# A change to a kernel

A Trainium2 kernel in raw Bass. Each change is traced through the code before it is run; then its result is given, and at the end why.

## The inputs

From the reference program:

~~~python
kernel_name = 'mk_recurrent_d2_jaxref_r8_2ba5a2'
~~~

The reference program's inputs, by name, type and shape:

~~~text
L0_attn_x: float32 [2, 1024, 128]
L0_attn_Wq: float32 [128, 128]
L0_attn_bq: float32 [128]
L0_attn_Wk: float32 [128, 128]
L0_attn_bk: float32 [128]
L0_attn_Wv: float32 [128, 128]
L0_attn_bv: float32 [128]
L0_attn_Wp: float32 [128, 128]
L0_attn_bp: float32 [128]
L0_attn_bias_table: float32 [249, 16]
L0_attn_temperature: float32 [1]
L0_ffn_router_w: float32 [8, 128]
L0_ffn_expert_bias: float32 [8]
L0_ffn_w1: float32 [8, 256, 128]
L0_ffn_w3: float32 [8, 256, 128]
L0_ffn_w2: float32 [8, 128, 256]
L0_ffn_sw1: float32 [2, 256, 128]
L0_ffn_sw3: float32 [2, 256, 128]
L0_ffn_sw2: float32 [2, 128, 256]
L1_attn_W_Q: float32 [128, 128]
L1_attn_W_K: float32 [128, 128]
L1_attn_W_V: float32 [128, 128]
L1_attn_W_O: float32 [128, 128]
L1_ffn_ln1_w: float32 [128]
L1_ffn_ln1_b: float32 [128]
L1_ffn_ln2_w: float32 [128]
L1_ffn_ln2_b: float32 [128]
L1_ffn_smha_sim: float32 [128, 8]
L1_ffn_smha_gates: float32 [8]
L1_ffn_q_proj: float32 [8, 128, 128]
L1_ffn_k_proj: float32 [8, 128, 128]
L1_ffn_v_proj: float32 [8, 128, 128]
L1_ffn_o_proj: float32 [8, 128, 128]
L1_ffn_moe_sim: float32 [128, 8]
L1_ffn_moe_gates: float32 [8]
L1_ffn_w1: float32 [8, 128, 128]
L1_ffn_w2: float32 [8, 128, 128]
~~~

## The kernel

This version passes the check below. Parts that the changes do not touch are left out, as marked.

~~~python
import math
from contextlib import ExitStack
import concourse.bass as bass
from concourse import mybir
F32 = mybir.dt.float32
BF16 = mybir.dt.bfloat16
ALU = mybir.AluOpType
ACT = mybir.ActivationFunctionType
AX = mybir.AxisListType
P = 128
C = 128
BATCH, SEQ = 2, 1024
TOK = BATCH * SEQ
NT = TOK // P
NC = TOK // 512
HEADS, HD = 16, 8
HG = 4
NG = HEADS // HG
GROUPS = BATCH * NG
KT = SEQ // P
PARTS = 3
STACK = PARTS * PARTS * HD
HID = 256
EXP = 8
FFN_SEQ = EXP + 2
REL = 249
DREV = 384
NEG = -1.0e30
LN_EPS = 1e-5
class Chain:
    def __init__(self, eng, sem):
        self.eng, self.sem, self.n, self.term = eng, sem, 0, 0
    def link(self, ins):
        self.n += 1
        ins.then_inc(self.sem, 1)
        self.eng.wait_ge(self.sem, self.term + self.n)
    def enter(self, it, per):
        self.start, self.per, self.term = self.n, per, it * per
    def leave(self, iters):
        assert self.n - self.start == self.per, (self.n - self.start, self.per)
        self.n, self.term = self.start + self.per * iters, 0
def t_steps(layer):
    if layer == 0:
        return [(h, k, 0) for h in range(2) for k in range(KT)]
    return [(h, k, max(0, k - 4 * h) * P) for h in range(2) for k in range(4 * h + 4)]
def s_units(layer):
    order = list(range(2, KT)) + [0, 1]
    return [(j, q, SEQ if layer == 0 else (q + 1) * P) for q in order for j in range(HG)]
def ring_plan(layer, carry, s_phase, t_phase):
    steps = t_steps(layer)
    n = len(steps)
    plan = [[] for _ in range(n)]
    first_of_half1 = next(i for i, s in enumerate(steps) if s[0] == 1)
    if carry:
        plan[1].append(("R", 1))
    if t_phase:
        plan[first_of_half1 + 1].append(("R", 0))
    if s_phase:
        units = s_units(layer)
        span = n - 2 if t_phase else n
        total, done, at = sum(u[2] for u in units), 0, 0
        for u in units:
            while at < span - 1 and done >= total * (at + 1) / span:
                at += 1
            plan[at].append(("S", u))
            done += u[2]
        plan[span - 1].append(("M",))
    return plan
def block_net(nc, a, out):
    ctx = ExitStack()
    with ctx:
        def sb(name, shape, dt=F32):
            return ctx.enter_context(nc.sbuf_tensor(name, shape, dt))
        def sem(name):
            return ctx.enter_context(nc.semaphore(name))
        def dram(name, shape, dt):
            return nc.dram_tensor(name, shape, dt).ap()
        q_dram = [dram(f"q_dram{l}", (GROUPS, HG, PARTS + 2, HD, SEQ), BF16) for l in range(2)]
        k_dram = [dram(f"k_dram{l}", (GROUPS, HG, PARTS, HD, SEQ), BF16) for l in range(2)]
        drev_dram = dram("drev_dram", (GROUPS, HG, PARTS, DREV), BF16)
        comb_dram = [dram(f"comb_dram{n}", (P, P), F32) for n in range(3)]
        PS = ctx.enter_context(nc.psum_tensor("PS", [P, 8 * 512], F32))
        def bank(n, lo=0, hi=512):
            return PS[:, n * 512 + lo:n * 512 + hi]
        xT = sb("xT", [P, TOK])
# ... lines 86 to 96 left out
        wk = sb("wk", [P, 2, C])
        wv = sb("wv", [P, 2, C])
        wo = sb("wo", [P, 2, NG, C])
        router = sb("router", [P, 3, EXP])
        simsq = sb("simsq", [P, 2, EXP])
        cols = sb("cols", [P, 10])
        bvb = sb("bvb", [P, C])
        erow = sb("erow", [P, 3, EXP])
        small = sb("small", [P, 10, NT])
        gl = sb("gl", [P, 3, 160])
        combT = sb("combT", [P, P])
        mx = sb("mx", [P, HG * KT])
        mres = sb("mres", [HG * KT, P])
        mrow = sb("mrow", [HG * KT, PARTS, P], BF16)
        fw = sb("fw", [P, 6 * 1024])
        arena = sb("arena", [P, 144 * 256])
        def at(kib, size):
            return arena[:, kib * 256:(kib + size) * 256]
        def bf(kib, size):
            return at(kib, size).bitcast(BF16)
        stack = {n: bf(k, 16).rearrange("p (s j t) -> p s j t", s=2, j=HG)
                 for n, k in (("Sq", 0), ("Sk", 16), ("Tq", 32), ("Tk", 48))}
        V = at(64, 8).rearrange("p (g k c) -> p g k c", g=GROUPS, k=KT)
        sT1 = at(64, 8)
        Vst = at(72, 8).rearrange("p (s k j c) -> p s k j c", s=2, k=KT, j=HG)
        Pr = at(80, 16).rearrange("p (s q) -> p s q", s=8)
        Osb = at(96, 4).rearrange("p (s q) -> p s q", s=2)
        OT = at(100, 32).rearrange("p (g q) -> p g q", g=GROUPS)
# ... lines 125 to 153 left out
        PT = at(128, 16).rearrange("p (k q) -> p k q", k=KT)
# ... lines 155 to 171 left out
        hi_done, rest_done, mid_done, split_done = sem("hi_done"), sem("rest_done"), sem("mid_done"), sem("split_done")
        qk_stored = [sem(f"qk_stored{l}") for l in range(2)]
        drev_ready, drev_stored = sem("drev_ready"), sem("drev_stored")
        lg_ps, gx_ready, ge_ready, comb_ready, cb_ps, cb_ev = (sem(n) for n in (
            "lg_ps", "gx_ready", "ge_ready", "comb_ready", "cb_ps", "cb_ev"))
        comb_stored = sem("comb_stored")
        sq_ready, gate_exp, gneg = sem("sq_ready"), sem("gate_exp"), sem("gneg")
        f_w = [sem(f"f_w{s}") for s in range(2)]
        f_c = [sem(f"f_c{s}") for s in range(2)]
        h_ps, a_made, g_made, y_done, y_ev = (sem(n) for n in ("h_ps", "a_made", "g_made", "y_done", "y_ev"))
        att = [{n: sem(f"{n}{l}") for n in (
            "ones_set", "s_ld0", "s_ld1", "t_ld0", "t_ld1", "h_ld0", "h_ld1", "m_ld",
            "ring_full", "ring_free", "st_ps", "e_done", "av_done", "o_ev", "m_ready", "ot_done", "v_staged", "pj_ps", "pj_ev")}
            for l in range(2)]
        rw_in, rw2_in = sem("rw_in"), sem("rw2_in")
        x_made, x_used, x_ev, vt_ps, vt_ev = (sem(n) for n in ("x_made", "x_used", "x_ev", "vt_ps", "vt_ev"))
        s1_ps, s1_max, s1_exp, s1_p, pt_ps, pt_ev, o1_ps, o1_ev = (sem(n) for n in (
            "s1_ps", "s1_max", "s1_exp", "s1_p", "pt_ps", "pt_ev", "o1_ps", "o1_ev"))
        ox_made, ox_used, hs_ev = sem("ox_made"), sem("ox_used"), sem("hs_ev")
        i_ps, i_gelu, i_g, i_used, moe_ps, moe_ev = (sem(n) for n in ("i_ps", "i_gelu", "i_g", "i_used", "moe_ps", "moe_ev"))
        fin_silu, fin_x, fin_ps, fin_ev, stored = (sem(n) for n in ("fin_silu", "fin_x", "fin_ps", "fin_ev", "stored"))
        W_LOADS = 28
        NS = [len(t_steps(l)) for l in range(2)]
        UNITS = len(s_units(0)) + 1
        def ring_base(G):
            return UNITS if isinstance(G, int) and G == 0 else (G - 1) * (UNITS + 2) + (2 * UNITS + 1)
        def ring_after_s(G):
            return UNITS if isinstance(G, int) and G == 0 else (G - 1) * (UNITS + 2) + (2 * UNITS + 1)
        def groups(eng, body, chain=None, per=0):
            body(0, 0, False, True)
            with eng.Fori(0, 3) as it:
                if chain:
                    chain.enter(it, per)
                body(it * 2 + 1, 1, True, True)
                body(it * 2 + 2, 0, True, True)
            if chain:
                chain.leave(3)
            body(GROUPS - 1, 1, True, False)
        block = ctx.enter_context(nc.Block())
        @block.sync
        def _(sp):
# ... lines 213 to 217 left out
            for l in range(2):
                for dst, src in ((wq, ("L0_attn_Wq", "L1_WQT")), (wk, ("L0_attn_Wk", "L1_WKT")), (wv, ("L0_attn_Wv", "L1_WVT"))):
                    sp.dma_start(dst[:, l, :], a[src[l]]).then_inc(w_in, 16)
                    n += 1
                w_v = a[("L0_attn_Wp", "L1_WOT")[l]].rearrange("(g j d) c -> j d g c", g=NG, j=HG)
                for j in range(HG):
                    sp.dma_start(wo[32 * j:32 * j + HD, l, :, :], w_v[j]).then_inc(w_in, 16)
                    n += 1
            for k, name in enumerate(("router_T", "L1_ffn_smha_sim", "L1_ffn_moe_sim")):
# ... lines 227 to 242 left out
            def store_qk(l):
                for which, sp32, dr, order in ((0, qsp, q_dram[l], (0, 1, 2, 0, 1)), (1, ksp, k_dram[l], (0, 1, 2))):
                    sp.wait_ge(split_done, 2 * l + which + 1)
                    for n_, part in enumerate(order):
                        for b in range(BATCH):
                            dst = dr[b * NG:(b + 1) * NG, :, n_, :, :].rearrange("g j d t -> (g j) d t")
                            sp.dma_start(dst, sp32[:, part, b * SEQ:(b + 1) * SEQ]).then_inc(qk_stored[l], 16)
            def load_stack(l, which, G, parity):
                ld = att[l][f"{which.lower()}_ld{parity}"]
                for j in range(HG):
                    for name, dr, np_, step in (("q", q_dram[l], PARTS + 2, 1), ("k", k_dram[l], PARTS, 0)):
                        src = bass.AP(tensor=dr.tensor, offset=G * (HG * np_ * HD * SEQ) + j * np_ * HD * SEQ,
                                      ap=[[step * HD * SEQ, PARTS], [SEQ, PARTS * HD], [1, SEQ]])
                        sp.dma_start(stack[which + name][0:STACK, parity, j, :], src).then_inc(ld, 16)
            def load_bias(G, parity):
                for j in range(HG):
                    src = bass.AP(tensor=drev_dram.tensor, offset=G * (HG * PARTS * DREV) + j * PARTS * DREV,
                                  ap=[[1, P], [DREV, PARTS], [1, 256]])
                    sp.dma_start(Hst[:, parity, j, :, :], src).then_inc(att[0][f"h_ld{parity}"], 16)
            def load_max(l, G, parity):
                A = att[l]
                sp.wait_ge(A["m_ready"], G + 1)
                for part in range(PARTS):
                    dst = stack["Tq"][STACK + part:STACK + part + 1, parity, :, :].rearrange("p j (q t) -> p (j q) t", t=P)
                    sp.dma_start(dst, mrow[:, part, :]).then_inc(A["m_ld"], 16)
            def attention_loads(l):
                A = att[l]
# ... lines 270 to 272 left out
                    sp.wait_ge(drev_stored, 16 * PARTS * BATCH)
                load_stack(l, "S", 0, 0)
                if l == 0:
                    load_bias(0, 0)
                load_stack(l, "T", 0, 0)
                load_stack(l, "S", 1, 1)
                if l == 0:
                    load_bias(1, 1)
                load_stack(l, "T", 1, 1)
            def attention_feed(l):
                A = att[l]
                NSJ = NS[l] * HG
                def feed(G, parity, first, s_next, t_next):
                    load_max(l, G, parity)
                    if not first and t_next:
                        sp.wait_ge(A["st_ps"], G * NSJ)
                        if l == 0:
                            load_bias(G + 1, 1 - parity)
                    if s_next:
                        sp.wait_ge(A["ring_full"], ring_after_s(G))
                        load_stack(l, "S", G + 2, parity)
                    if not first and t_next:
                        load_stack(l, "T", G + 1, 1 - parity)
                feed(0, 0, True, True, False)
                with sp.Fori(0, 2) as it:
                    feed(it * 2 + 1, 1, False, True, True)
                    feed(it * 2 + 2, 0, False, True, True)
                feed(5, 1, False, True, True)
                feed(6, 0, False, False, True)
                feed(7, 1, False, False, False)
            store_qk(0)
            sp.wait_ge(drev_ready, 1)
            for part in range(PARTS):
                for b in range(BATCH):
                    dst = drev_dram[b * NG:(b + 1) * NG, :, part, :].rearrange("g j n -> (g j) n")
                    sp.dma_start(dst, dpart[:, part, :]).then_inc(drev_stored, 16)
            sp.wait_ge(cb_ev, 1)
            sp.dma_start(comb_dram[0], combT[:, :]).then_inc(comb_stored, 16)
            sp.wait_ge(comb_stored, 16)
            sp.wait_ge(qk_stored[0], 16 * 16)
            comb_rows = comb_dram[0].rearrange("(e t) k -> e (t k)", e=EXP)
            def load_gate(e, slot):
                sp.dma_start(cwb[:, slot, :], comb_rows[e].partition_broadcast(P)).then_inc(f_c[slot], 16)
            load_gate(0, 1)
            def next_expert(n, slot, routed):
                sp.wait_ge(y_done, n * 8 + 8)
                sp.dma_start(fw0[:, slot, 0:768], a["ffn_w"][n + 2]).then_inc(f_w[slot], 16)
                if routed:
                    load_gate(n + 1, slot)
# ... lines 322 to 337 left out
            sp.wait_ge(comb_stored, 32)
            sp.wait_ge(att[1]["pj_ev"], NC)
            rows = comb_dram[1].rearrange("(e t) k -> e (t k)", e=EXP)
            for e in range(EXP):
# ... lines 342 to 354 left out
        def _(pool):
# ... lines 356 to 375 left out
            def attention(l):
                A = att[l]
                if l == 0:
                    pool.wait_ge(split_done, 2)
                    pool.wait_ge(cb_ev, 1)
                else:
                    pool.wait_ge(cb_ev, 2)
                pool.wait_ge(v_ev, 4 * (l + 1))
                own.link(g.memset(Vst[:, :, :, :, :], 0.0))
                own.link(g.memset(Vst[:, :, :, :, HD:HD + 1], 1.0))
                g.memset(stack["Tk"][64:96, :, :, :], 1.0).then_inc(A["ones_set"], 1)
                pool.wait_ge(A["ones_set"], 1)
                def stage(G, parity, carry, s_phase):
                    if carry:
                        pool.wait_ge(A["av_done"], (G - 1) * NS[l])
                    src = V[:, G, :, :].rearrange("p k (j c) -> p k j c", j=HG)
                    g.tensor_copy(Vst[:, parity, :, :, 0:HD], src).then_inc(A["v_staged"], 1)
                groups(pool, stage)
            attention(0)
            attention(1)
        @block.scalar
        def _(act):
            s = nc.scalar
            def copies(first, dst, count_from):
                for c in range(NC):
                    act.wait_ge(tr_ps, count_from + c + 1)
                    s.activation(dst(c), bank(first + c), ACT.Copy).then_inc(tr_ev, 1)
            def split_hi(l):
                for n, (src, dst) in enumerate(((q32, qsp), (k32, ksp))):
                    act.wait_ge(q_ev if n == 0 else k_ev, 4 * (l + 1))
                    s.activation(dst[:, 0, :], src, ACT.Copy).then_inc(hi_done, 1)
                for n, (src, dst) in enumerate(((q32, qsp), (k32, ksp))):
                    act.wait_ge(rest_done, 2 * l + n + 1)
                    s.activation(dst[:, 1, :], src, ACT.Copy).then_inc(mid_done, 1)
            def gate_exps(n):
                act.wait_ge(gx_ready, n)
                s.activation(gated[:, :, :], gated[:, :, :], ACT.Exp).then_inc(ge_ready, 1)
            def attention(l):
                A = att[l]
                steps = t_steps(l)
                n_exp = len(steps) * HG
                def evac(G, half):
                    if half == 0:
                        act.wait_ge(A["av_done"], G * len(steps) + sum(1 for x in steps if x[0] == 0))
                    else:
                        act.wait_ge(A["av_done"], (G + 1) * len(steps))
                    s.activation(Osb[:, half, :], bank(7), ACT.Copy).then_inc(A["o_ev"], 1)
                def body(G, parity, carry, s_phase):
                    first_of_half1 = next(i for i, x in enumerate(steps) if x[0] == 1)
                    for i, (h, kt, off) in enumerate(steps):
                        for j in range(HG):
                            m = HG * i + j
                            act.wait_ge(A["st_ps"], G * n_exp + m + 1)
                            if i >= 2:
                                act.wait_ge(A["av_done"], G * len(steps) + i - 1)
                            elif carry:
                                act.wait_ge(A["av_done"], G * len(steps) + i - 1)
                            w = 512 - off
                            s.activation(Pr[:, m % 8, 0:w], bank(4 + m % 3, 0, w), ACT.Exp).then_inc(A["e_done"], 1)
                        if i == 0 and carry:
                            act.wait_ge(A["ring_free"], ring_base(G))
                            evac(G - 1, 1)
                        if i == first_of_half1:
                            if carry:
                                act.wait_ge(A["ring_free"], ring_base(G))
                            evac(G, 0)
                groups(act, body)
                act.wait_ge(A["ring_free"], ring_base(GROUPS - 1) + 2)
                evac(GROUPS - 1, 1)
            def root_var(n):
                act.wait_ge(var_ready, n)
                s.activation(small[:, 2, :], small[:, 1, :], ACT.Sqrt).then_inc(rstd_ready, 1)
            def root_squares(n):
                act.wait_ge(ss_ready, n)
                s.activation(gl[:, n, 128:152], gl[:, n, 128:152], ACT.Sqrt).then_inc(norm_ready, 1)
# ... lines 451 to 460 left out
            s.activation(gl[:, 0, 0:2 * EXP], erow[:, 1:3, :].rearrange("p a e -> p (a e)"), ACT.Exp, scale=-1.0).then_inc(gate_exp, 1)
            def silu_units(n_term, base):
                for u in range(8):
                    act.wait_ge(h_ps, n_term + base + u + 1)
                    if not (isinstance(n_term, int) and base + u < 2):
                        act.wait_ge(g_made, n_term + base + u - 1)
                    s.activation(fa[:, u % 2, :], bank(2 * (u % 2)), ACT.Silu).then_inc(a_made, 1)
            silu_units(0, 0)
# ... lines 469 to 492 left out
            for c in range(NC):
                act.wait_ge(att[1]["pj_ps"], c + 1)
                if c == 0:
                    act.wait_ge(att[1]["v_staged"], GROUPS)
                s.activation(sT1[:, 512 * c:512 * (c + 1)], bank(c), ACT.Copy).then_inc(att[1]["pj_ev"], 1)
            with act.Fori(0, BATCH) as b:
                act.wait_ge(x_used, b * EXP + EXP)
# ... lines 500 to 534 left out
        def _(dve):
            own = Chain(dve, dve_own)
            v = nc.vector
            mean, var, rs, dd = small[:, 0, :], small[:, 1, :], small[:, 2, :], small[:, 3, :]
            def layer_norm(n, src, dst, ready=None):
                for t in range(NT):
                    if ready and t % 4 == 0:
# ... lines 542 to 557 left out
            def split_rest(l):
                for n, (src, dst) in enumerate(((q32, qsp), (k32, ksp))):
                    dve.wait_ge(hi_done, 2 * l + n + 1)
                    v.tensor_tensor(src, src, dst[:, 0, :], ALU.subtract).then_inc(rest_done, 1)
                for n, (src, dst) in enumerate(((q32, qsp), (k32, ksp))):
                    dve.wait_ge(mid_done, 2 * l + n + 1)
                    v.tensor_tensor(dst[:, 2, :], src, dst[:, 1, :], ALU.subtract).then_inc(split_done, 1)
            def per_token(x):
                return x.unsqueeze(2).to_broadcast([P, NT, EXP])
            def per_expert(x):
                return x.unsqueeze(1).to_broadcast([P, NT, EXP])
            def gate(n):
# ... lines 570 to 593 left out
                v.tensor_tensor(comb[:, :, :].rearrange("p e t -> p t e"), gated[:, :, :], per_token(small[:, 9, :]),
                                ALU.mult).then_inc(comb_ready, 1)
                dve.wait_ge(cb_ps, n + 1)
                v.tensor_copy(combT[:, :], bank((1, 5, 5)[n], 0, P)).then_inc(cb_ev, 1)
            def gate_logits(n):
                dve.wait_ge(lg_ps, n + 1)
                v.tensor_copy(gl[:, n, 0:152], bank(4, 0, 152)).then_inc(ss_ready, 1)
                dve.wait_ge(norm_ready, n)
                own.link(v.tensor_scalar(gl[:, n, 128:152], gl[:, n, 128:152], 1e-12, None, ALU.max))
                own.link(v.reciprocal(gl[:, n, 128:152], gl[:, n, 128:152]))
                raw = gl[:, n, 0:128].rearrange("p (t e) -> p t e", e=EXP)
                own.link(v.tensor_tensor(lg[:, :, :], raw, per_token(gl[:, n, 128:144]), ALU.mult))
                own.link(v.tensor_tensor(lg[:, :, :], lg[:, :, :], per_expert(gl[:, n, 144:152]), ALU.mult))
                own.link(v.tensor_tensor(lg[:, :, :], lg[:, :, :], per_expert(erow[:, n, :]), ALU.subtract))
            def attention(l):
                A = att[l]
                def unit(U, parity, what):
                    dve.wait_ge(A["ring_full"], U + 1)
                    lo = 1024 * parity
                    if what[0] == "S":
                        j, q, w = what[1]
                        v.reduce_max(mx[:, j * KT + q:j * KT + q + 1], PS[:, lo:lo + w], axis=AX.X).then_inc(A["ring_free"], 1)
                    elif what[0] == "R":
                        G, half = what[1]
                        dst = OT[:, G, 512 * half:512 * (half + 1)]
                        v.reciprocal(dst, PS[:, lo:lo + 512]).then_inc(A["ring_free"], 1)
                        dve.wait_ge(A["ring_free"], U + 1)
                        v.tensor_tensor(dst, dst, Osb[:, half, :], ALU.mult).then_inc(A["ot_done"], 1)
                    else:
                        G = what[1]
                        n = HG * KT
                        src = PS[0:n, lo:lo + P]
                        if not (isinstance(G, int) and G == 0):
                            dve.wait_ge(A["m_ld"], G * 48)
                        own.link(v.tensor_scalar(mrow[:, 0, :], src, -1.0, None, ALU.mult))
                        v.scalar_tensor_tensor(mres[:, :], src, -1.0, mrow[:, 0, :], ALU.mult, ALU.subtract).then_inc(A["ring_free"], 1)
                        dve.wait_ge(A["ring_free"], U + 1)
                        own.link(v.tensor_copy(mrow[:, 1, :], mres[:, :]))
                        v.tensor_tensor(mrow[:, 2, :], mres[:, :], mrow[:, 1, :], ALU.subtract).then_inc(A["m_ready"], 1)
                def units(G, U, parity, plan):
                    n = 0
                    for step in plan:
                        for what in step:
                            if what[0] == "R":
                                what = ("R", (G - 1 if what[1] else G, what[1]))
                            if what[0] == "M":
                                what = ("M", G + 1)
                            unit(U + n, (parity + n) % 2, what)
                            n += 1
                def body(G, parity, carry, s_phase):
                    base = ring_base(G)
                    base_parity = ring_base(2 - parity if carry else 0) % 2
                    units(G, base, base_parity, ring_plan(l, carry, s_phase, True))
                units(-1, 0, 0, ring_plan(l, False, True, False))
                groups(dve, body, own, 4)
                last = ring_base(GROUPS - 1) + 2
                unit(last, last % 2, ("R", (GROUPS - 1, 1)))
            def x_ready(c):
                dve.wait_ge(x_in[c], 16)
            layer_norm(1, xtok, ztok, x_ready)
            dve.wait_ge(w_in, 16 * (W_LOADS + 1))
            own.link(v.tensor_scalar(qscale, temp, 0.1, 10.0, ALU.max, ALU.min))
            own.link(v.tensor_scalar(qscale, qscale, math.sqrt(C), None, ALU.mult))
            own.link(v.reciprocal(qscale, qscale))
            for c in range(NC):
                dve.wait_ge(q_ps, c + 1)
                v.tensor_scalar(q32[:, 512 * c:512 * (c + 1)], bank(4 + c), bq, qscale, ALU.add, ALU.mult).then_inc(q_ev, 1)
            def values(l, first):
                for c in range(NC):
                    dve.wait_ge(v_ps, 4 * l + c + 1)
                    b, k0 = c // 2, 4 * (c % 2)
                    dst = V[:, b * NG:(b + 1) * NG, k0:k0 + 4, :].rearrange("p g k c -> p k g c")
                    src = bank(first + c).rearrange("p (k g c) -> p k g c", k=4, g=NG)
                    if l == 0:
                        bias = bvb[:, :].rearrange("p (g c) -> p g c", g=NG).unsqueeze(1).to_broadcast([P, 4, NG, 32])
                        v.tensor_tensor(dst, src, bias, ALU.add).then_inc(v_ev, 1)
                    else:
                        v.tensor_copy(dst, src).then_inc(v_ev, 1)
            values(0, 4)
            split_rest(0)
# ... lines 674 to 688 left out
            own.link(v.reciprocal(erow[:, 1:3, :].rearrange("p a e -> p (a e)"), gl[:, 0, 0:2 * EXP]))
            v.tensor_tensor(simsq[:, :, :], router[:, 1:3, :], router[:, 1:3, :], ALU.mult).then_inc(gneg, 1)
            def ffn_units(n_term, base, slot, routed):
                for u in range(8):
                    U = base + u
# ... lines 694 to 712 left out
            for c in range(NC):
                dve.wait_ge(att[0]["pj_ps"], c + 1)
                part = slice(512 * c, 512 * (c + 1))
                dve.wait_ge(y_ev, c + 1)
                own.link(v.scalar_tensor_tensor(n1T[:, part], bank(c), bp, n1T[:, part], ALU.add, ALU.mult))
                v.tensor_tensor(xT[:, part], xT[:, part], n1T[:, part], ALU.add).then_inc(att[0]["pj_ev"], 1)
            layer_norm(2, xtok, ztok, lambda c: dve.wait_ge(tr_ev, 8 + c + 1))
            dve.wait_ge(z_ready, 8)
            layer_norm(3, ztok, zz)
            for c in range(NC):
                dve.wait_ge(q_ps, 4 + c + 1)
                v.tensor_scalar(q32[:, 512 * c:512 * (c + 1)], bank(c), 1.0 / math.sqrt(HD), None, ALU.mult).then_inc(q_ev, 1)
            values(1, 0)
            split_rest(1)
            gate_logits(1)
            gate(1)
            attention(1)
            dve.wait_ge(att[1]["pj_ev"], NC)
            dve.wait_ge(rw_in, 16 * EXP)
            with dve.Fori(0, BATCH) as b:
# ... lines 733 to 760 left out
                for e in range(EXP):
                    if e == 0:
                        dve.wait_ge(o1_ev, b * 2 + 2)
                    if e >= 2:
                        dve.wait_ge(ox_used, b * EXP + e - 1)
                    v.tensor_tensor(Xe[:, e % 2, :], attnT[:, tok], rwb[:, e, tok], ALU.mult).then_inc(ox_made, 1)
                dve.wait_ge(ox_used, b * EXP + EXP)
                for c in range(2):
# ... lines 769 to 775 left out
            with dve.Fori(0, BATCH) as b:
                for u in range(2 * EXP):
                    e, c = u // 2, u % 2
                    dve.wait_ge(i_gelu, b * 16 + u + 1)
                    if u >= 4:
                        dve.wait_ge(i_used, b * 16 + u - 3)
                    v.tensor_tensor(gg[:, u % 4, :], ga[:, u % 4, :], rwb[:, e, bass.ds(b * SEQ + 512 * c, 512)], ALU.mult).then_inc(i_g, 1)
                dve.wait_ge(i_used, b * 16 + 16)
                for c in range(2):
# ... lines 785 to 792 left out
        def _(pe):
            def mm(out_, lhsT, rhs, start=True, stop=True):
                return nc.tensor.matmul(out_, lhsT, rhs, start=start, stop=stop)
            def transposes(src, first, ready):
                for c in range(NC):
                    ready(c)
                    for k in range(4):
                        ins = nc.tensor.transpose(bank(first + c, P * k, P * (k + 1)), src(4 * c + k), ident[:, :])
                    ins.then_inc(tr_ps, 1)
            def project(l, w, first, done, ready):
                for c in range(NC):
                    ready(c)
                    mm(bank(first + c), w[:, l, :], xnT[:, 512 * c:512 * (c + 1)]).then_inc(done, 1)
            def project_v(l, first, ready):
                for c in range(NC):
                    ready(c)
                    for k in range(4):
                        t = 4 * c + k
                        ins = mm(bank(first + c, P * k, P * (k + 1)), xnT[:, t * P:(t + 1) * P], wv[:, l, :])
                    ins.then_inc(v_ps, 1)
            def comb_T(n, b_):
                pe.wait_ge(comb_ready, n + 1)
                nc.tensor.transpose(bank(b_, 0, P), comb[:, :, :].rearrange("p e t -> p (e t)"), ident[:, :]).then_inc(cb_ps, 1)
            def gate_products(n, srcT):
                pe.wait_ge(sq_ready, n)
                pe.wait_ge(gneg, 1)
                sq = zz.rearrange("p t c -> p (t c)")
                for t in range(NT):
                    mm(bank(4, 8 * t, 8 * t + 8), srcT[:, t * P:(t + 1) * P], router[:, n, :])
                    mm(bank(4, 128 + t, 129 + t), sq[:, t * P:(t + 1) * P], ones[:, 0:1])
                mm(bank(4, 144, 152), ones[:, :], simsq[:, n - 1, :]).then_inc(lg_ps, 1)
            def attention(l):
                A = att[l]
# ... lines 826 to 828 left out
                def s_unit(U, parity, j, q, w, slot):
                    lo = 1024 * parity
                    queries = stack["Sq"][0:STACK, slot, j, q * P:(q + 1) * P]
                    for k0 in range(0, w, 512):
                        k1 = min(w, k0 + 512)
                        extra = []
                        if l == 0 and q < 2 and k0 == 512:
                            h0 = 256 if q == 0 else 384
                            extra = [(h0, flip[:, :], Hst[:, slot, j, part, 0:512 - h0]) for part in range(PARTS)]
                        if l == 1 and k1 == w:
                            extra = [(k1 - k0 - P, identb[:, :], mask_qk[:, :])]
                        ins = mm(PS[:, lo + k0:lo + k1], queries, stack["Sk"][0:STACK, slot, j, k0:k1], stop=not extra)
                        for n, (c0, lhsT, rhs) in enumerate(extra):
                            ins = mm(PS[:, lo + k0 + c0:lo + k1], lhsT, rhs, start=False, stop=n == len(extra) - 1)
                    ins.then_inc(A["ring_full"], 1)
                def unit(U, parity, what, slot):
                    if not (isinstance(U, int) and U < 2):
                        pe.wait_ge(A["ring_free"], U - 1)
                    if what[0] == "S":
                        s_unit(U, parity, *what[1], slot)
                    elif what[0] == "R":
                        G, half = what[1]
                        pe.wait_ge(A["o_ev"], G * 2 + half + 1)
                        mm(PS[:, 1024 * parity:1024 * parity + 512], sel[:, :], Osb[:, half, :]).then_inc(A["ring_full"], 1)
                    else:
                        pe.wait_ge(A["ring_free"], U)
                        nc.tensor.transpose(PS[0:HG * KT, 1024 * parity:1024 * parity + P], mx[:, :], ident[:, :])\
                            .then_inc(A["ring_full"], 1)
                def st_step(G, i, parity, carry):
                    h, kt, off = steps[i]
                    for j in range(HG):
                        m = HG * i + j
                        if m >= 3:
                            pe.wait_ge(A["e_done"], G * n_st + m - 2)
                        elif carry:
                            pe.wait_ge(A["e_done"], G * n_st)
                        w = 512 - off
                        q0 = 512 * h + off
                        dst = bank(4 + m % 3, 0, w)
                        extra = []
                        if l == 0 and h == 0 and kt == KT - 2:
                            extra = [(0, Hst[:, parity, j, part, 0:P], flip[:, :]) for part in range(PARTS)]
                        if l == 0 and h == 0 and kt == KT - 1:
                            extra = [(q * P, Hst[:, parity, j, part, P * (1 - q):P * (2 - q)], flip[:, :])
                                     for q in range(2) for part in range(PARTS)]
                        if l == 1 and kt * P == q0:
                            extra = [(0, identb[:, :], mask_kq[:, :])]
                        ins = mm(dst, stack["Tk"][0:STACK + PARTS, parity, j, kt * P:(kt + 1) * P],
                                 stack["Tq"][0:STACK + PARTS, parity, j, q0:q0 + w], stop=not extra)
                        for n, (c0, lhsT, rhs) in enumerate(extra):
                            ins = mm(bank(4 + m % 3, c0, c0 + P), lhsT, rhs, start=False, stop=n == len(extra) - 1)
                        ins.then_inc(A["st_ps"], 1)
                def av_step(G, i, parity):
                    h, kt, off = steps[i]
                    pe.wait_ge(A["e_done"], G * n_st + HG * (i + 1))
                    if i == 0:
                        pe.wait_ge(A["v_staged"], G + 1)
                        if not (isinstance(G, int) and G == 0):
                            pe.wait_ge(A["o_ev"], G * 2)
                    if i == half0:
                        pe.wait_ge(A["o_ev"], G * 2 + 1)
                    last = i + 1 == len(steps) or steps[i + 1][0] != h
                    for j in range(HG):
                        ins = mm(PS[32 * j:32 * (j + 1), 7 * 512 + off:8 * 512], Vst[:, parity, kt, j, :],
                                 Pr[:, (HG * i + j) % 8, 0:512 - off], start=kt == 0, stop=last)
                    ins.then_inc(A["av_done"], 1)
                def body(G, parity, carry, s_phase):
                    plan = ring_plan(l, carry, s_phase, True)
                    U = 0
                    base = ring_base(G)
                    base_parity = ring_base(2 - parity if carry else 0) % 2
                    for i in range(len(steps)):
                        if i == 0:
                            wait_loads("t", G, parity)
                            pe.wait_ge(A["m_ld"], G * 48 + 48)
                            if s_phase:
                                wait_loads("s", G + 1, 1 - parity)
                                if l == 0:
                                    wait_bias(G + 1, 1 - parity)
                        st_step(G, i, parity, carry)
                        for what in plan[i]:
                            if what[0] == "R":
                                what = ("R", (G - 1 if what[1] else G, what[1]))
                            unit(base + U, (base_parity + U) % 2, what, 1 - parity)
                            U += 1
                        if i == 0 and carry:
                            av_step(G - 1, len(steps) - 1, 1 - parity)
                        if i > 0:
                            av_step(G, i - 1, parity)
                def wait_loads(which, G, parity):
                    pe.wait_ge(A[f"{which}_ld{parity}"], (G - parity) * 64 + 128)
                def wait_bias(G, parity):
                    pe.wait_ge(A[f"h_ld{parity}"], (G - parity) * 32 + 64)
                wait_loads("s", 0, 0)
                if l == 0:
                    wait_bias(0, 0)
                U = 0
                for step in ring_plan(l, False, True, False):
                    for what in step:
                        unit(U, U % 2, what, 0)
                        U += 1
                groups(pe, body)
                av_step(GROUPS - 1, len(steps) - 1, 1)
                last = ring_base(GROUPS - 1) + 2
                unit(last, last % 2, ("R", (GROUPS - 1, 1)), 0)
                pe.wait_ge(A["ot_done"], 2 * GROUPS)
                for c in range(NC):
                    for g in range(NG):
                        ins = mm(bank(c), wo[:, l, g, :], OT[:, (c // 2) * NG + g, 512 * (c % 2):512 * (c % 2 + 1)],
                                 start=g == 0, stop=g == NG - 1)
                    ins.then_inc(A["pj_ps"], 1)
            pe.wait_ge(const_done, 1)
            transposes(lambda t: xtok[:, t, :], 4, lambda c: pe.wait_ge(x_in[c], 16))
            transposes(lambda t: ztok[:, t, :], 0, lambda c: pe.wait_ge(z_ready, c + 1))
            pe.wait_ge(w_in, 16 * (W_LOADS + 1))
            project(0, wq, 4, q_ps, lambda c: pe.wait_ge(tr_ev, 4 + c + 1))
            project(0, wk, 0, k_ps, lambda c: None)
            project_v(0, 4, lambda c: pe.wait_ge(q_ev, c + 1))
# ... lines 947 to 951 left out
            def up(n_term, U, u, slot, ready):
                if u == 0:
                    pe.wait_ge(f_w[slot], ready)
                if not (isinstance(n_term, int) and U < 2):
                    pe.wait_ge(g_made, n_term + U - 1)
                x = xnT[:, 512 * (u // 2):512 * (u // 2 + 1)]
                w0 = 128 * (u % 2)
                mm(bank(2 * (u % 2)), fw0[:, slot, w0:w0 + 128], x)
                mm(bank(2 * (u % 2) + 1), fw0[:, slot, 256 + w0:256 + w0 + 128], x).then_inc(h_ps, 1)
            def down(n_term, U, u, slot, first, last):
                pe.wait_ge(g_made, n_term + U + 1)
                w0 = 512 + 128 * (u % 2)
                mm(bank(4 + u // 2), fw0[:, slot, w0:w0 + 128], fg[:, u % 4, :], start=first and u % 2 == 0,
                   stop=last and u % 2 == 1).then_inc(y_done, 1)
            def expert(n_term, base, slot, ready, first=False, last=False, carry=False, flush=True):
                for u in range(8):
                    if u >= 2:
                        down(n_term, base + u - 2, u - 2, slot, first, last)
                    elif carry:
                        down(n_term, base + u - 2, 6 + u, 1 - slot, False, False)
                    up(n_term, base + u, u, slot, ready)
                if flush:
                    down(n_term, base + 6, 6, slot, first, last)
                    down(n_term, base + 7, 7, slot, first, last)
# ... lines 976 to 984 left out
            attention(0)
            transposes(lambda t: xT[:, t * P:(t + 1) * P], 4, lambda c: pe.wait_ge(att[0]["pj_ev"], c + 1))
            transposes(lambda t: ztok[:, t, :], 0, lambda c: pe.wait_ge(z_ready, 4 + c + 1))
            transposes(lambda t: zz[:, t, :], 4, lambda c: pe.wait_ge(z_ready, 8 + c + 1))
# ... lines 989 to 997 left out
            pe.wait_ge(fw_in, 16 * 6)
            pe.wait_ge(att[1]["pj_ev"], NC)
            with pe.Fori(0, BATCH) as b:
                for e in range(EXP):
# ... lines 1002 to 1012 left out
                def scores(qt):
                    w = (qt + 1) * P
                    if qt >= 2:
                        pe.wait_ge(s1_p, b * KT + qt - 1)
                    lo = 1024 * (qt % 2)
                    for k0 in range(0, w, 512):
                        k1 = min(w, k0 + 512)
                        ins = mm(PS[:, lo + k0:lo + k1], qT[:, qt * P:(qt + 1) * P], kT[:, k0:k1], stop=k1 != w)
                    ins = mm(PS[:, lo + w - P:lo + w], identb[:, :], mask_qk[:, :], start=False)
                    ins.then_inc(s1_ps, 1)
                def p_transposes(qt):
                    pe.wait_ge(s1_p, b * KT + qt + 1)
                    if qt:
                        pe.wait_ge(pt_ev, b * KT + qt)
                    for k in range(qt + 1):
                        ins = nc.tensor.transpose(PS[:, 2048 + k * P:2048 + (k + 1) * P], P1[:, qt % 2, k * P:(k + 1) * P], ident[:, :])
                    ins.then_inc(pt_ps, 1)
                def values(half):
                    pe.wait_ge(pt_ev, b * KT + 4 * half + 4)
                    for kt in range(4 * half + 4):
                        off = max(0, kt - 4 * half) * P
                        ins = mm(bank(6 + half, off, 512), vtok[:, kt, :], PT[:, kt, off:512], start=kt == 0, stop=kt == 4 * half + 3)
                    ins.then_inc(o1_ps, 1)
# ... lines 1036 to 1072 left out
_NAMES = ["L0_attn_x", "L0_attn_Wq", "L0_attn_bq", "L0_attn_Wk", "L0_attn_bk", "L0_attn_Wv", "L0_attn_bv", "L0_attn_Wp",
# ... lines 1074 to 1076 left out
def kernel(**inputs):
# ... lines 1078 to 1086 left out
    def experts(w1, w3, w2):
        down = w2.transpose(0, 2, 1).reshape(w2.shape[0], 2, 128, 128).transpose(0, 2, 1, 3).reshape(w2.shape[0], 128, 256)
        return np.concatenate([w1.transpose(0, 2, 1), w3.transpose(0, 2, 1), down], axis=2)
# ... lines 1090 to 1094 left out
    for name, value in laid.items():
        value = np.ascontiguousarray(value)
        arrays["in_" + name] = value
        args[name] = nc.dram_tensor("in_" + name, value.shape, mybir.dt.from_np(value.dtype), kind="ExternalInput").ap()
    out = nc.dram_tensor("out_x", (BATCH, SEQ, C), F32, kind="ExternalOutput").ap()
# ... lines 1100 to 1103 left out
~~~

## The check

Each version is built for the chip and then run in the instruction-level simulator with its race detector on. The run must end, and the outputs must be finite and agree with the reference within bounds. A version can fail by a data race, a semaphore race, a deadlock, NaN or inf, wrong values, a read of memory that it has not written, or a refusal by the build. The simulator fills memory that was never written with NaN and refuses most reads of bytes that still belong to an earlier tile.

## Change 1, to the kernel above

~~~diff
--- before.py
+++ after.py
@@ -52,9 +52,11 @@
     plan = [[] for _ in range(n)]
     first_of_half1 = next(i for i, s in enumerate(steps) if s[0] == 1)
     if carry:
-        plan[1].append(("R", 1))
+        plan[3].append(("Q", 1))
+        plan[5].append(("R", 1))
     if t_phase:
-        plan[first_of_half1 + 1].append(("R", 0))
+        plan[first_of_half1 + 3].append(("Q", 0))
+        plan[first_of_half1 + 5].append(("R", 0))
     if s_phase:
         units = s_units(layer)
         span = n - 2 if t_phase else n
@@ -64,7 +66,7 @@
                 at += 1
             plan[at].append(("S", u))
             done += u[2]
-        plan[span - 1].append(("M",))
+        plan[span if t_phase else span - 1].append(("M",))
     return plan
 def block_net(nc, a, out):
     ctx = ExitStack()
@@ -106,6 +108,8 @@
         gl = sb("gl", [P, 3, 160])
         combT = sb("combT", [P, P])
         mx = sb("mx", [P, HG * KT])
+        sums = sb("sums", [P, 2, 16])
+        rsums = sb("rsums", [P, 2, 16])
         mres = sb("mres", [HG * KT, P])
         mrow = sb("mrow", [HG * KT, PARTS, P], BF16)
         fw = sb("fw", [P, 6 * 1024])
@@ -181,7 +185,7 @@
         h_ps, a_made, g_made, y_done, y_ev = (sem(n) for n in ("h_ps", "a_made", "g_made", "y_done", "y_ev"))
         att = [{n: sem(f"{n}{l}") for n in (
             "ones_set", "s_ld0", "s_ld1", "t_ld0", "t_ld1", "h_ld0", "h_ld1", "m_ld",
-            "ring_full", "ring_free", "st_ps", "e_done", "av_done", "o_ev", "m_ready", "ot_done", "v_staged", "pj_ps", "pj_ev")}
+            "ring_full", "ring_free", "st_ps", "e_done", "av_done", "o_ev", "m_ready", "v_staged", "sum_in", "sum_inv", "rrow_in", "pj_ps", "pj_ev")}
             for l in range(2)]
         rw_in, rw2_in = sem("rw_in"), sem("rw2_in")
         x_made, x_used, x_ev, vt_ps, vt_ev = (sem(n) for n in ("x_made", "x_used", "x_ev", "vt_ps", "vt_ev"))
@@ -282,17 +286,24 @@
             def attention_feed(l):
                 A = att[l]
                 NSJ = NS[l] * HG
+                def sums_back(G, half):
+                    sp.wait_ge(A["sum_inv"], G * 2 + (half + 1))
+                    sp.dma_start(Osb[HD:P:32, half, :].rearrange("j (c e) -> j c e", e=16), rsums[:, half, :]).then_inc(A["rrow_in"], 16)
                 def feed(G, parity, first, s_next, t_next):
                     load_max(l, G, parity)
-                    if not first and t_next:
+                    if l == 0 and not first and t_next:
                         sp.wait_ge(A["st_ps"], G * NSJ)
-                        if l == 0:
-                            load_bias(G + 1, 1 - parity)
+                        load_bias(G + 1, 1 - parity)
+                    if not first:
+                        sums_back(G - 1, 1)
+                    if l == 1 and not first and t_next:
+                        sp.wait_ge(A["st_ps"], G * NSJ)
                     if s_next:
                         sp.wait_ge(A["ring_full"], ring_after_s(G))
                         load_stack(l, "S", G + 2, parity)
                     if not first and t_next:
                         load_stack(l, "T", G + 1, 1 - parity)
+                    sums_back(G, 0)
                 feed(0, 0, True, True, False)
                 with sp.Fori(0, 2) as it:
                     feed(it * 2 + 1, 1, False, True, True)
@@ -300,6 +311,7 @@
                 feed(5, 1, False, True, True)
                 feed(6, 0, False, False, True)
                 feed(7, 1, False, False, False)
+                sums_back(GROUPS - 1, 1)
             store_qk(0)
             sp.wait_ge(drev_ready, 1)
             for part in range(PARTS):
@@ -385,12 +397,16 @@
                 own.link(g.memset(Vst[:, :, :, :, HD:HD + 1], 1.0))
                 g.memset(stack["Tk"][64:96, :, :, :], 1.0).then_inc(A["ones_set"], 1)
                 pool.wait_ge(A["ones_set"], 1)
-                def stage(G, parity, carry, s_phase):
-                    if carry:
-                        pool.wait_ge(A["av_done"], (G - 1) * NS[l])
+                def stage(G, parity):
                     src = V[:, G, :, :].rearrange("p k (j c) -> p k j c", j=HG)
                     g.tensor_copy(Vst[:, parity, :, :, 0:HD], src).then_inc(A["v_staged"], 1)
-                groups(pool, stage)
+                def body(G, parity, carry, s_phase):
+                    if s_phase:
+                        if carry:
+                            pool.wait_ge(A["av_done"], G * NS[l])
+                        stage(G + 1, 1 - parity)
+                stage(0, 0)
+                groups(pool, body)
             attention(0)
             attention(1)
         @block.scalar
@@ -420,6 +436,8 @@
                     else:
                         act.wait_ge(A["av_done"], (G + 1) * len(steps))
                     s.activation(Osb[:, half, :], bank(7), ACT.Copy).then_inc(A["o_ev"], 1)
+                    act.wait_ge(A["o_ev"], G * 2 + (half + 1))
+                    act.dma_start(sums[:, half, :], Osb[HD:P:32, half, :].rearrange("j (c e) -> j c e", e=16)).then_inc(A["sum_in"], 16)
                 def body(G, parity, carry, s_phase):
                     first_of_half1 = next(i for i, x in enumerate(steps) if x[0] == 1)
                     for i, (h, kt, off) in enumerate(steps):
@@ -616,9 +634,7 @@
                     elif what[0] == "R":
                         G, half = what[1]
                         dst = OT[:, G, 512 * half:512 * (half + 1)]
-                        v.reciprocal(dst, PS[:, lo:lo + 512]).then_inc(A["ring_free"], 1)
-                        dve.wait_ge(A["ring_free"], U + 1)
-                        v.tensor_tensor(dst, dst, Osb[:, half, :], ALU.mult).then_inc(A["ot_done"], 1)
+                        v.tensor_tensor(dst, Osb[:, half, :], PS[:, lo:lo + 512], ALU.mult).then_inc(A["ring_free"], 1)
                     else:
                         G = what[1]
                         n = HG * KT
@@ -630,10 +646,16 @@
                         dve.wait_ge(A["ring_free"], U + 1)
                         own.link(v.tensor_copy(mrow[:, 1, :], mres[:, :]))
                         v.tensor_tensor(mrow[:, 2, :], mres[:, :], mrow[:, 1, :], ALU.subtract).then_inc(A["m_ready"], 1)
+                def invert(n, half):
+                    dve.wait_ge(A["sum_in"], n * 16 + 16)
+                    v.reciprocal(rsums[:, half, :], sums[:, half, :]).then_inc(A["sum_inv"], 1)
                 def units(G, U, parity, plan):
                     n = 0
                     for step in plan:
                         for what in step:
+                            if what[0] == "Q":
+                                invert(G * 2 - what[1], what[1])
+                                continue
                             if what[0] == "R":
                                 what = ("R", (G - 1 if what[1] else G, what[1]))
                             if what[0] == "M":
@@ -646,6 +668,7 @@
                     units(G, base, base_parity, ring_plan(l, carry, s_phase, True))
                 units(-1, 0, 0, ring_plan(l, False, True, False))
                 groups(dve, body, own, 4)
+                invert(2 * GROUPS - 1, 1)
                 last = ring_base(GROUPS - 1) + 2
                 unit(last, last % 2, ("R", (GROUPS - 1, 1)))
             def x_ready(c):
@@ -848,15 +871,15 @@
                         s_unit(U, parity, *what[1], slot)
                     elif what[0] == "R":
                         G, half = what[1]
-                        pe.wait_ge(A["o_ev"], G * 2 + half + 1)
+                        pe.wait_ge(A["rrow_in"], G * 32 + 16 * half + 16)
                         mm(PS[:, 1024 * parity:1024 * parity + 512], sel[:, :], Osb[:, half, :]).then_inc(A["ring_full"], 1)
                     else:
                         pe.wait_ge(A["ring_free"], U)
                         nc.tensor.transpose(PS[0:HG * KT, 1024 * parity:1024 * parity + P], mx[:, :], ident[:, :])\
                             .then_inc(A["ring_full"], 1)
-                def st_step(G, i, parity, carry):
+                def st_step(G, i, parity, carry, heads):
                     h, kt, off = steps[i]
-                    for j in range(HG):
+                    for j in heads:
                         m = HG * i + j
                         if m >= 3:
                             pe.wait_ge(A["e_done"], G * n_st + m - 2)
@@ -905,16 +928,21 @@
                                 wait_loads("s", G + 1, 1 - parity)
                                 if l == 0:
                                     wait_bias(G + 1, 1 - parity)
-                        st_step(G, i, parity, carry)
-                        for what in plan[i]:
-                            if what[0] == "R":
-                                what = ("R", (G - 1 if what[1] else G, what[1]))
-                            unit(base + U, (base_parity + U) % 2, what, 1 - parity)
-                            U += 1
-                        if i == 0 and carry:
-                            av_step(G - 1, len(steps) - 1, 1 - parity)
-                        if i > 0:
-                            av_step(G, i - 1, parity)
+                        todo = [w for w in plan[i] if w[0] != "Q"]
+                        for j in range(HG):
+                            st_step(G, i, parity, carry, (j,))
+                            if j == 1:
+                                if i == 0 and carry:
+                                    av_step(G - 1, len(steps) - 1, 1 - parity)
+                                if i > 0:
+                                    av_step(G, i - 1, parity)
+                            now = len(todo) if j == HG - 1 else 0 if j == 1 and len(todo) < 3 else 1
+                            for what in todo[:now]:
+                                if what[0] == "R":
+                                    what = ("R", (G - 1 if what[1] else G, what[1]))
+                                unit(base + U, (base_parity + U) % 2, what, 1 - parity)
+                                U += 1
+                            todo = todo[now:]
                 def wait_loads(which, G, parity):
                     pe.wait_ge(A[f"{which}_ld{parity}"], (G - parity) * 64 + 128)
                 def wait_bias(G, parity):
@@ -931,7 +959,7 @@
                 av_step(GROUPS - 1, len(steps) - 1, 1)
                 last = ring_base(GROUPS - 1) + 2
                 unit(last, last % 2, ("R", (GROUPS - 1, 1)), 0)
-                pe.wait_ge(A["ot_done"], 2 * GROUPS)
+                pe.wait_ge(A["ring_free"], last + 1)
                 for c in range(NC):
                     for g in range(NG):
                         ins = mm(bank(c), wo[:, l, g, :], OT[:, (c // 2) * NG + g, 512 * (c % 2):512 * (c % 2 + 1)],
~~~

### Trace

1. The hunks in order.
- `ring_plan`: adds `("Q", half)` at steps 3 and first_of_half1+3, moves R to 5 and first_of_half1+5, and moves M to `plan[span]`.
- New SBUF `sums` and `rsums`, [128, 2, 16] F32 each.
- Semaphores: `ot_done` removed; `sum_in`, `sum_inv`, `rrow_in` added per layer.
- SP: `sums_back` writes rows 8, 40, 72, 104 of `Osb`; `feed` is reordered.
- Pool: stages group G+1 one body ahead.
- ACT: `evac` issues a DMA from `Osb` to `sums`.
- DVE: R becomes one multiply, `invert` does the reciprocal, and one extra invert runs at the end.
- PE: R waits on `rrow_in`; `st_step` runs per head, with units and `av_step` interleaved; the final wait is on `ring_free`.

2. Shapes and values. `Osb[HD:P:32, half, :]` is 4 rows of 512, viewed as [4, 32, 16]; `sums[:, half, :]` is [128, 16]. Both hold 2048 elements, and the partition step sits in dim 0 on both DMA sides. Passing loads already pair [3, 24, 1024] with 72 partitions, so unequal splits are accepted. The way back uses the same order, so row 32j+8 receives its own reciprocals. `sums` is filled on all 128 partitions before `v.reciprocal` reads it. The multiply has one PSUM input, which VectorE allows. Row 8 of `OT` now holds 1/sum² instead of 1. The printed `wo` loads write only rows 32j to 32j+7; the setting of other rows is left out, but the old value 1 there already needed zero weights. Growth is 256 bytes per partition.

3. Ring counts. Body 0 has R0, 32 S and M, which is UNITS+1; later bodies have UNITS+2; body 7 has R1 and R0. Q takes no ring slot: DVE does `continue` and PE filters it from `todo`. For layer 0 (n=16, first_of_half1=8) R0 is at 13 and M at 14. For layer 1 (n=12, first_of_half1=4) R0 is at 9 and M at 10. Both engines read the same list order, so `ring_base` still matches. M links `own` twice per body, so two bodies per trip still give 4.

4. Can PE's new interleaving deadlock? `av_step(G, i-1)` now precedes heads 2 and 3 of step i. It needs `e_done` through step i-1, whose scores were all issued earlier. ACT's exp at step i needs `av_done` only through step i-2. `evac(G-1, 1)` needs the last AV of G-1, issued at i=0 after head 1. ACT finishes its four exps first, and heads 2 and 3 follow without needing that evacuation. `av_step(0)` runs at i=1 and waits `o_ev` for G*2, after that evacuation. No cycle appears.

5. SP order. `feed(G)` does `load_max(G)`, then `sums_back(G-1, 1)`, then the S and T loads, then `sums_back(G, 0)`. M for group G is finished in body G-1, and `ring_full` at `ring_base(G)` and `st_ps` at G*NSJ are also reached from body G-1. `sums_back(G, 0)` waits 2G+1 inversions; that inversion comes before M of the same body on DVE, and the next `load_max` comes after it. For G=7 the extra `sums_back(7, 1)` matches `invert(15, 1)`. This closes.

6. Pool. `stage(G+1, 1-parity)` overwrites the slot of G-1 after `av_done >= G*NS[l]`, which covers every AV through G-1. Stages 0 and 1 are first uses of their slots. Eight stages increment `v_staged` to 8.

7. Reuse of `Osb`, `sums`, `rsums`. `evac(G, 0)` and `evac(G-1, 1)` both wait `ring_free >= ring_base(G)`, which covers R(G-1, 0) and R(G-2, 1) respectively. R completes only after `rrow_in`, hence after the inversion and both DMAs of that half. The DMA out of `Osb` waits for `o_ev`; the DMA back follows `sum_in` through DVE. Data ordering closes.

8. `rrow_in` is one semaphore for both halves. Can two such DMAs overlap? `sums_back(G, 0)` waits for Q0, which DVE reaches after R(G-1, 1); that R needed PE's wait on the earlier `rrow_in`. `sums_back(G, 1)` waits for an inversion behind R(G, 0). They never overlap.

9. `sum_in` is likewise one semaphore. DVE waits `n*16 + 16` for DMA number n. The Trainium skill's DMA page says that completion is not FIFO per issuing engine, and that two in-flight DMAs sharing a semaphore let the later one's increments fill the earlier one's count. So DMA n must be complete before DMA n+1 is issued.
- `evac(G, 1)` after `evac(G, 0)`: `ring_free` includes R(G, 0), so ordered.
- `evac(G, 0)` after `evac(G-1, 1)`: its `ring_free` wait stops at `ring_base(G)`, before R(G-1, 1). `av_done` and the exps' `st_ps` waits in between remain to order them.
- Layer 0: `evac(G, 0)` needs AV of step 7, issued at i=8. PE's R(G-1, 1) at i=5 already waited `rrow_in`. Ordered.

10. Layer 1: `evac(G, 0)` needs `av_done >= G*12 + 4`, so AV of step 3, issued at i=4 after head 1. R(G-1, 1) comes at i=5, too late to help. With S units, total 18432 over span 10 puts two S units in `plan[3]` (done 6144 and 6912) and two in `plan[4]`. At i=4, head 0, PE issues the first unit of `plan[4]`, waiting `ring_free >= U-1`, so the first S of `plan[3]` must be freed. DVE frees it behind Q1, which waits for `sum_in`. For bodies 1 to 6 this orders the DMAs, through the ring alone.

11. Body 7 of layer 1 has `s_phase` False: `body(GROUPS - 1, 1, True, False)`. Its plan is Q1 at 3, R1 at 5, Q0 at 7, R0 at 9, with no S units. PE passes steps 0 to 4 without touching the ring. ACT issues DMA 13 (group 6, half 1) after step 0. After step 4 it waits `ring_base(7)` and `av_done >= 88`, writes `Osb[:, 0]`, waits its own `o_ev`, and issues DMA 14. Does anything on that path imply DMA 13 landed? Score steps wait for `e_done`, AV for `e_done`, `v_staged` and `o_ev`, and exps for `st_ps` and `av_done`. `rrow_in` is waited on only at i=5. Nothing does. DVE's wait `sum_in >= 13*16 + 16 = 224` can therefore be met by DMA 14's increments joined with part of DMA 13's.

12. Timing usually lands DMA 13 well before DMA 14, since four steps of exps lie between, so values would likely be right in one simulated run. A race detector judges order, not duration. The passing code's `t_ld0`/`t_ld1`, `f_c[slot]` and `x_in[c]` separate such streams.

13. Weighing: deadlock, operand legality, ring counts and buffer reuse close on printed lines. The one open fault is the shared `sum_in` in the last group of layer 1, where the S units that ordered every other group are absent. A semaphore race reported at that wait is the forecast; the remaining doubt is whether the detector treats DMAs of one ACT queue as ordered.

Verdict before the run: it fails with a semaphore race (chance of passing: 36 in 100).

### Result

The version failed with a semaphore race.

~~~text
SemaphoreRace: Activation (I-3188) increments semaphore 189:sum_in1 from 224 to 240 and is not ordered after DVE (I-5103)'s wait for it >= 224, which can be met by Activation (I-3135) (incremented it to 224) and also by this update: on hardware the wait may pass after either.
~~~

## Trying a fix

Step 11 found this fault: Activation I-3135 is DMA 13, reaching 224 on `sum_in1`; I-3188 is DMA 14, reaching 240; DVE I-5103 is the wait in `invert(13, 1)`. The repair must order DMA 14 after that wait, which `sum_inv` reaching 14 proves.

~~~diff
--- before.py
+++ after.py
@@ -457,4 +457,5 @@
                             if carry:
                                 act.wait_ge(A["ring_free"], ring_base(G))
+                                act.wait_ge(A["sum_inv"], G * 2)
                             evac(G, 0)
                 groups(act, body)
~~~

The reciprocal for `(G-1, 1)` raises `sum_inv` to 2G after DVE's `sum_in` wait, so ACT issues the next DMA only afterwards. The added wait could deadlock only if Q1 needed `evac(G, 0)`; Q1 needs units of steps 0 to 2 and the earlier DMA. No semaphore or space is added. The other half switch already waits on `ring_free`. A hidden fault after the reported point in layer 1 remains possible, but the printed tail closes. Chance of passing: 88 in 100.

The patched version passed the check.

The pass confirms that ordering ACT's next DMA behind DVE's count closes the race without a deadlock; the patched version was not run on a chip. The patch cures the fault and keeps the change. It sits before the `Osb` copy as well as the DMA, so in layer 1's last group it also orders that copy after the earlier inversion, which the fault does not call for. By the printed code a wait just before `act.dma_start` for half 0 would do; that was not run. The "must" before the run was too strong: the rule is also met if DMA 14 is ordered after DMA 13's own increments, or if the two halves do not share a semaphore.

## Why change 1 failed

The rule, from the Trainium skill's DMA page and the settled behaviour of waits: when one semaphore counts a stream of DMAs, an increment that a wait does not count is safe if it is ordered after that wait, or after the increments that the wait counts; otherwise it races. Two DMAs of one issuing engine are not such an order. Before the change no DMA carried the sums: DVE took the reciprocal from PSUM, and PE's R unit waited on `o_ev`, raised by ACT's own copies.

A chip could be harmed: the page says a later DMA's early increments can fill an earlier count, so DVE could invert stale sums. Several exp steps lie between the two DMAs, and how often this would happen is not shown.

The trace in hindsight. The forecast was right. Steps 9 to 11 decided it and hold: the shared `sum_in`, the S units that order bodies 1 to 6, and their absence in body 7. Step 12's judgement that the detector goes by order rather than duration was a guess; the result settles it, together with step 13's doubt: the increments of these two DMAs issued by ACT are not taken as ordered. Step 2 relied partly on left-out settings of `wo` rows. The single `rrow_in` of step 8 remains in the patched version, and so does the single `sum_in`, now with the missing order supplied by `sum_inv`.

To carry over. When one semaphore counts a stream of DMAs, check for every trip, above all the last one where a phase drops out, that the next DMA's increments are ordered after the wait on the previous one or after the increments which that wait counts; otherwise add such an order, or give each buffer its own semaphore and check the same within each buffer's stream.
